# A change to a kernel

A Trainium2 kernel in raw Bass. Each change is traced through the code before it is run; then its result is given, and at the end why.

## The inputs

The reference program's inputs, by name, type and shape:

~~~text
L0_attn_hidden_states: float32 [4, 512, 1024]
L0_attn_Wq: float32 [1024, 1024]
L0_attn_Wk: float32 [1024, 1024]
L0_attn_Wv: float32 [1024, 1024]
L0_attn_Wo: float32 [1024, 1024]
L0_ffn_weight: float32 [1024, 1024]
L0_ffn_bias: float32 [1024]
L0_ffn_gate_w: float32 [8, 1024]
L0_ffn_in_channel_scale: float32 [8, 1024]
L0_ffn_out_channel_scale: float32 [8, 1024]
~~~

## The kernel

This version passes the check below. Parts that the changes do not touch are left out, as marked.

~~~python
from contextlib import ExitStack
import concourse.bass as bass
from concourse import mybir
F32 = mybir.dt.float32
F32R = mybir.dt.float32r
ALU = mybir.AluOpType
ACT = mybir.ActivationFunctionType
AX = mybir.AxisListType
P = 128
BATCH, SEQ, EMBED = 4, 512, 1024
KT = EMBED // P
QT = SEQ // P
HEADS, HEAD_DIM = 16, 64
PAIRS = HEADS // 2
EXPERTS = 8
HALF = EMBED // 2
LN_EPS = 1e-5
STEPS = 2 * 2 * PAIRS
# ... lines 19 to 21 left out
PHI, PLO = 0, 1
SCORE_BANKS = (((3, 0),), ((2, 0), (0, 384)), ((1, 0),))
PT_BANKS = (((0, 0),), ((1, 0), (3, 384)), ((2, 0),))
PT_WIDTH = (512, 512, 256)
P_COL = {3: 0, 2: 512, 0: 896, 1: 1024}
# ... lines 27 to 37 stand in the diff
def ffn_block(nc, block, io, keep, xn, xn_store, z_store):
    with ExitStack() as ctx:
        def sb(name, shape, dt):
            return ctx.enter_context(nc.sbuf_tensor(name, shape, dt))
        def psum(name, shape, dt=F32):
            return ctx.enter_context(nc.psum_tensor(name, shape, dt))
        sem = keep["sem"]
        x_tiles, xn_full, xs_full = keep["x_tiles"], keep["xn_full"], keep["xs_full"]
        X_SLOT = (0, 1, 2, 5, 3, 4, 0, 1, 2, 5, 3, 4, 0, 1, 2, 5)
        x_slots = [x_tiles[:, i, :] for i in range(3)] + [keep["w_stage"][:, i, :] for i in range(3)]
        x_tile = [x_slots[slot] for slot in X_SLOT]
# ... lines 49 to 51 left out
        logit_t = sb("ff_logit_t", [2 * EXPERTS, SEQ], F32)
# ... lines 53 to 100 left out
        def _(sp):
            def load(n):
# ... lines 103 to 106 left out
                sp.dma_start(x_tile[n], io["x"][n * P:(n + 1) * P, :]).then_inc(x_in[slot], 16)
            def load_rows(t):
                sp.dma_start(weight_row(t), io["weight_t"][t * P:(t + 1) * P, :]).then_inc(w_in[t], 16)
            def load_table(c):
                sp.dma_start(chan_rows[:, c, :], (io["in_scale"], io["out_scale"])[c]).then_inc(chan_in_sem[c], 16)
            def store_xn(j):
                sp.wait_ge(x_lo, 8 * (j + 1))
                sp.dma_start(xn_store[j, :, 0, :, :], raw(xn[j][PHI][:])).then_inc(xn_out[j], 16)
                sp.dma_start(xn_store[j, :, 1, :, :], raw(xn[j][PLO][:])).then_inc(xn_out[j], 16)
            def store_z(n):
                sp.wait_ge(z_add, n + 1)
                sp.dma_start(z_store[n * P:(n + 1) * P, :], z[:, n % 2, :]).then_inc(z_out[n % 2], 16)
            load(0)
            load(1)
            sp.dma_start(gate_raw[:].rearrange("p k e -> p (k e)"), io["gate_t"]).then_inc(gate_in, 16)
# ... lines 122 to 132 left out
            sp.dma_start(keep["bias"][:], io["bias"].rearrange("(a n) -> a n", a=1).to_broadcast([P, EMBED])).then_inc(bias_in, 16)
            for n in range(6, 10):
                load(n)
            sp.sem_inc(keep["xn_ok"], 2 * PAIRS)
            for j in range(BATCH):
# ... lines 138 to 145 left out
                if j == 2:
                    sp.wait_ge(x_tr, 2 * BATCH * QT)
                    for m, w in enumerate(("wq", "wk", "wv")):
                        rows = w_rows[:, m, :].rearrange("p (k n) -> p k n", k=KT)
                        sp.dma_start(rows, io[w].rearrange("(k p) n -> p k n", p=P)[:, :, 0:P]).then_inc(keep["w_in"][m], 16)
                if j == BATCH - 1:
                    for k in range(2):
                        wait_xs_low(sp, len(ROUNDS) - 1, KT - 2 + k)
                    sp.dma_start(keep["rope"][:], io["rope"].rearrange("c p n -> p c n")).then_inc(keep["rope_in"], 16)
# ... lines 155 to 159 left out
        def _(pe):
# ... lines 161 to 173 left out
            def gate(r, tiles=range(QT)):
                hi, lo = xn[r % 2]
                cols = slice(tiles[0] * P, (tiles[-1] + 1) * P)
                pe.wait_ge(x_lo, 2 * (QT * r + tiles[-1] + 1))
                if r >= 1:
                    pe.wait_ge(route_sb, r)
                for k in range(KT):
                    pe.matmul(small_ps[0:2 * EXPERTS, cols], keep["gate_t"][:, k, :], hi[:, k, cols], start=(k == 0), stop=False)
                    last = pe.matmul(small_ps[0:2 * EXPERTS, cols], keep["gate_t"][:, k, :], lo[:, k, cols],
                                     start=False, stop=(k == KT - 1))
                if tiles[-1] == QT - 1:
                    last.then_inc(gate_mm, 1)
# ... lines 186 to 259 left out
            for j in range(BATCH):
                more = j + 1 < BATCH
# ... lines 262 to 296 left out
        def _(act):
# ... lines 298 to 300 left out
            def gate_w_high():
                act.wait_ge(gate_in, 16)
                act.activation(keep["gate_t"][:, :, 0:EXPERTS], gate_raw[:], ACT.Copy).then_inc(gate_w_hi, 1)
# ... lines 304 to 330 left out
            def route_exp(r):
                count = ROUNDS[r][2] - ROUNDS[r][1]
# ... lines 333 to 388 left out
            for j in range(BATCH):
                more = j + 1 < BATCH
# ... lines 391 to 430 left out
        def _(dve):
            chain = [0]
            roots = [0]
            def then(ins):
                chain[0] += 1
                ins.then_inc(ln_a, 1)
                dve.wait_ge(ln_a, chain[0])
            def gate_w_low():
                dve.wait_ge(gate_w_hi, 1)
                dve.tensor_tensor(keep["gate_t"][:, :, EXPERTS:2 * EXPERTS], gate_raw[:],
                                  raw(keep["gate_t"][:, :, 0:EXPERTS]), ALU.subtract).then_inc(tables, 1)
            def ln_tile(n, t):
                slot = X_SLOT[n + t]
                dve.wait_ge(x_in[slot], 16 * X_SLOT[:n + t + 1].count(slot))
# ... lines 445 to 447 left out
            def ln_moments(last, count):
# ... lines 449 to 452 left out
                dve.tensor_scalar(ln[:, 0, 0:count], moments[:, 0:count, 1], LN_EPS, None, ALU.add).then_inc(ln_var, 1)
# ... lines 454 to 465 left out
            def ln_apply(n, t):
                dve.tensor_scalar(x_tile[n + t], x_tile[n + t], moments[:, t, 0:1], ln[:, 6, t:t + 1],
                                  ALU.subtract, ALU.mult).then_inc(normed, 1)
# ... lines 469 to 475 left out
            def x_low(n):
                j, t = divmod(n, QT)
                tok = slice(t * P, (t + 1) * P)
                for b in range(2):
                    dve.wait_ge(x_full, 2 * n + b + 1)
                    ks = slice(4 * b, 4 * b + 4)
                    dve.tensor_tensor(xn[j % 2][PLO][:, ks, tok], x_bank(n, b), raw(xn[j % 2][PHI][:, ks, tok]),
                                      ALU.subtract).then_inc(x_lo, 1)
            def router(r):
                count = ROUNDS[r][2] - ROUNDS[r][1]
# ... lines 486 to 490 left out
                dve.tensor_tensor(rt, rt, rm[:, 0, :].unsqueeze(2).to_broadcast(wide), ALU.subtract).then_inc(shifted, 1)
# ... lines 492 to 501 left out
                for c in (32, 96):
                    dve.tensor_tensor(route4[:, 0:count, c:c + EXPERTS], rt, raw(route4[:, 0:count, 0:EXPERTS]),
                                      ALU.subtract).then_inc(route_ok, 1)
            def scale(r, ks):
                toks = tokens(r)
                for k in ks:
# ... lines 508 to 510 left out
                    dve.tensor_tensor(xs_full[:, k % 2, toks],
                                      tr_ps[:, k % 2, :, :].rearrange("p a b -> p (a b)")[:, 0:toks.stop - toks.start],
                                      xn_full[:, k, toks], ALU.mult).then_inc(scaled, 1)
            def chan_low(c):
                table = keep[("chan_in", "chan_out")[c]]
                dve.wait_ge(chan_hi, c + 1)
                dve.tensor_tensor(table[64:P, :], chan_rows[64:P, c, :], raw(table[64:P, :]), ALU.subtract).then_inc(chan_lo, 1)
            def z_scale(n):
# ... lines 519 to 522 left out
                dve.tensor_tensor(z[:, n % 2, :].rearrange("p (a b) -> p a b", a=2), z_ps[n % 2][:], out_sc[:],
                                  ALU.mult).then_inc(z_mul, 1)
# ... lines 525 to 549 left out
            for j in range(BATCH):
                more = j + 1 < BATCH
# ... lines 552 to 578 left out
        def _(pool):
# ... lines 580 to 585 left out
            def z_bias(n):
                pool.wait_ge(z_mul, n + 1)
                pool.tensor_tensor(z[:, n % 2, :], z[:, n % 2, :], keep["bias"][:], ALU.add).then_inc(z_add, 1)
# ... lines 589 to 592 left out
            pool.memset(raw(route4[:]), 0.0).then_inc(route_zero, 1)
# ... lines 594 to 601 left out
            for j in range(1, BATCH):
# ... lines 603 to 605 left out
                for t in range(3):
                    z_bias(n + t)
                    if j == BATCH - 1:
                        pool.wait_ge(keep["w_high"], t + 1)
                        pool.tensor_tensor(keep["w_lo"][t][:].rearrange("p k n -> p (k n)"), w_rows[:, t, :],
                                           raw(keep["w_hi"][t][:]).rearrange("p k n -> p (k n)"), ALU.subtract)\
# ... lines 612 to 616 left out
def attention_block(nc, block, io, keep, xn, xn_store, z_store, att_store, out):
    with ExitStack() as ctx:
        def sb(name, shape, dt):
            return ctx.enter_context(nc.sbuf_tensor(name, shape, dt))
        def psum(name, shape):
            return ctx.enter_context(nc.psum_tensor(name, shape, F32))
        sem = keep["sem"]
        w_raw = [keep["w_stage"][:, m, :].rearrange("p (k n) -> p k n", k=KT) for m in range(3)]
        w_hi, w_lo = keep["w_hi"], keep["w_lo"]
        rope = keep["rope"]
# ... lines 627 to 658 stand in the diff
        zeroed = sem("at_zeroed")
        projected = sem("at_projected")
        rot_read, rot_a, rot_done = sem("at_rot_read"), sem("at_rot_a"), sem("at_rot_done")
        high_done, qk_ready = sem("at_high_done"), sem("at_qk_ready")
        v_copied, v_tr, v_high, v_ready = sem("at_v_copied"), sem("at_v_tr"), sem("at_v_high"), sem("at_v_ready")
        scored, maxed, expd = sem("at_scored"), sem("at_maxed"), sem("at_expd")
        causal_ok, seen = sem("at_causal_ok"), sem("at_seen")
        inverted, normed = sem("at_inverted"), sem("at_normed")
        pt_tr, pt_high, pt_ready = sem("at_pt_tr"), sem("at_pt_high"), sem("at_pt_ready")
        pv_done, half_copied, merged = sem("at_pv_done"), sem("at_half_copied"), sem("at_merged")
        att_out = [sem(f"at_att_out{p}") for p in range(2)]
        wo_in, wo_high = [sem(f"at_wo_in{i}") for i in range(3)], sem("at_wo_high")
        wo_low_pool, wo_low_dve = sem("at_wo_low_pool"), sem("at_wo_low_dve")
        att_in, xz_in = [sem(f"at_att_in{p}") for p in range(2)], [sem(f"at_xz_in{p}") for p in range(2)]
# ... lines 673 to 683 stand in the diff
            else:
                engine.wait_ge(wo_low_pool, k + 1 - sum(d < k for d in WO_ON_DVE))
        def loop(engine, step):
            step(0, 0, 0)
            step(0, 1, 1)
            with engine.Fori(1, STEPS // 2) as i:
# ... lines 690 to 692 left out
        def _(sp):
            def load_weights(idx, pair):
                for m in range(3):
                    if not isinstance(idx, int) or idx >= 1:
                        sp.wait_ge(w_ready[m], idx)
                    sp.dma_start(w_raw[m], w_dram[m][:, :, bass.ts(pair, P)]).then_inc(w_in[m], 16)
            def store(a, parity):
                sp.wait_ge(merged, 2 * a + 2)
                sp.dma_start(att_store[a], att_t[parity][:]).then_inc(att_out[parity], 16)
# ... lines 702 to 708 left out
            for b in range(2):
                sp.wait_ge(projected, 3 * (2 * PAIRS - 2 + b) + 3)
                for part in (PHI, PLO):
                    sp.dma_start(raw(xn[b][part][:]), xn_store[b, :, part, :, :]).then_inc(xn_in, 16)
                sp.wait_ge(xn_in, 32 * (b + 1))
                sp.sem_inc(xn_ok, 1 if b == 0 else 2 * PAIRS - 1)
            store(2 * PAIRS - 3, 1)
            store(2 * PAIRS - 2, 0)
            with sp.Fori(PAIRS + 1, 2 * PAIRS) as idx:
                load_weights(idx, idx - PAIRS)
                store(2 * idx - 3, 1)
                store(2 * idx - 2, 0)
            def load_wo(k):
                if k < 3:
                    sp.wait_ge(w_ready[k], 2 * PAIRS)
                else:
                    wait_wo(sp, k - 3)
                sp.dma_start(wo_raw[:, k % 3, :], io["wo"][k * P:(k + 1) * P, :]).then_inc(wo_in[k % 3], 16)
            att_view = att_store.rearrange("(f h b) p n -> f b p h n", f=2, h=PAIRS)
            def load_att(n):
                half, b = divmod(n // QT, 2)
# ... lines 730 to 736 stand in the diff
                  .then_inc(att_in[n % 2], 16)
# ... lines 738 to 748 stand in the diff
            load_wo(3)
            sp.wait_ge(rot_done, 2 * STEPS - 1)
            load_att(0)
            load_wo(4)
            load_wo(5)
            sp.wait_ge(rot_done, 2 * STEPS)
# ... lines 755 to 773 stand in the diff
        def _(pe):
            def project(i, s, b, m, ks=range(KT)):
                bank = (0, 1, 0)[m]
                if ks[0] == 0:
                    if b == 0:
# ... lines 779 to 783 left out
                    elif later(s, 1):
                        pe.wait_ge((v_copied, v_ready)[m], s)
                hi, lo = xn[b]
                for k in ks:
                    last = split_matmuls(pe, proj_ps[bank][:], (w_hi[m][:, k, :], w_lo[m][:, k, :]), (hi[:, k, :], lo[:, k, :]),
                                         first=(k == 0), final=(k == KT - 1))
                if ks[-1] == KT - 1:
                    last.then_inc(projected, 1)
            def v_transposes(s):
# ... lines 793 to 796 left out
                last.then_inc(v_tr, 1)
            def scores(a, h, parity):
                n = 2 * a + h
                pe.wait_ge(qk_ready, 2 * a + 2)
                if not later(a, 2):
                    pe.wait_ge(zeroed, 4)
                for bank, tiles in enumerate(SCORE_BANKS):
# ... lines 804 to 811 left out
                    last.then_inc(scored, 1)
            def prob_transposes(n, h, uses):
                if uses[0] == 0:
                    pe.wait_ge(normed, n + 1)
                for u in uses:
# ... lines 817 to 826 left out
                    last.then_inc(pt_tr, 1)
            def values(a, n, h, parity):
# ... lines 829 to 831 left out
                if later(n, 1):
                    pe.wait_ge(merged, n)
                for kt in range(QT):
                    v = v_hl[parity][:, kt, 2 * h:2 * h + 2, :].rearrange("p a d -> p (a d)")
                    cols = slice(PT_COL[kt], PT_COL[kt] + (QT - kt) * P)
# ... lines 837 to 863 left out
            def output(n, p, o, ks, first=False, final=False):
                for k in ks:
                    if first:
                        wait_wo(pe, k)
                    cols = slice(o * HALF, (o + 1) * HALF)
                    last = split_matmuls(pe, y_ps[p][o][:], (w_hi[p][:, k, :], w_lo[p][:, k, :]),
                                         (wo_part[k][PHI][:, cols], wo_part[k][PLO][:, cols]), first=(k == 0), final=(k == KT - 1))
                if o == 1 and ks[-1] == KT - 1:
                    last.then_inc(y_mm, 1)
# ... lines 873 to 886 left out
            output(0, 0, 0, range(5, 6), first=True)
# ... lines 888 to 890 left out
            output(0, 0, 0, range(6, 7), first=True)
            output(0, 0, 1, range(6, 7))
            prob_transposes(2 * s - 1, 1, (2,))
            output(0, 0, 0, range(7, 8), first=True)
            output(0, 0, 1, range(7, 8))
            values(s - 1, 2 * s - 1, 1, 1)
            pe.wait_ge(att_split, 2)
            for o in range(2):
                output(1, 1, o, range(KT))
            def output_tile(n, p):
                pe.wait_ge(att_split, n + 1)
# ... lines 902 to 910 stand in the diff
                act.wait_ge(w_in[m], 16 * idx + 16)
                if not isinstance(idx, int) or idx >= 1:
                    act.wait_ge(projected, 3 * (2 * idx - 1) + m + 1)
                act.activation(w_hi[m][:], w_raw[m], ACT.Copy).then_inc(w_high, 1)
            def q_high(s, b):
                act.wait_ge(rot_done, 2 * s + 1)
                if later(s, 2):
                    act.wait_ge(scored, 6 * (s - 1))
                for h, rows in enumerate(pair_rows):
                    last = act.activation(q_st[b][h][rows, :], rotated[0][rows, :], ACT.Copy)
                last.then_inc(high_done, 1)
            def k_high(s, b, h):
                act.wait_ge(rot_done, 2 * s + 2)
                for dup in pair_rows:
                    last = act.activation(k_hh[b][h][dup, :], rotated[1][pair_rows[h], :], ACT.Copy)
                if h == 1:
                    last.then_inc(high_done, 1)
            def v_copy(s):
                act.wait_ge(projected, 3 * s + 3)
                if later(s, 1):
                    act.wait_ge(v_tr, s)
                act.activation(v_t[:], proj_ps[0][:], ACT.Copy).then_inc(v_copied, 1)
            def v_hi(a, parity):
                act.wait_ge(v_tr, a + 1)
                if later(a, 2):
                    act.wait_ge(pv_done, 2 * a - 2)
                act.activation(v_hl[parity][:, :, 0:4:3, :], proj_ps[1][:].rearrange("p (t h d) -> p t h d", t=QT, h=2),
                               ACT.Copy).then_inc(v_high, 1)
            def exps(n, h, banks=(0, 1, 2)):
                for bank in banks:
                    tiles = SCORE_BANKS[bank]
                    act.wait_ge(maxed, 3 * n + bank + 1)
                    if bank == 0 and later(n, 2):
                        act.wait_ge(pt_tr, 3 * n - 3)
                    for t, col in tiles:
                        width = (t + 1) * P
                        last = act.activation(prob[h][:, P_COL[t]:P_COL[t] + width], score_ps[bank][:, col:col + width],
                                              ACT.Exp, scale=-1.0, bias=neg_max[h][:, t:t + 1], accum_out=row_sum[h][:, t:t + 1])
                    last.then_inc(expd, 1)
            def pt_hi_parts(n, h, uses=(0, 1, 2)):
                for u in uses:
                    act.wait_ge(pt_tr, 3 * n + u + 1)
                    if u == 0 and later(n, 2):
                        act.wait_ge(pv_done, n - 1)
                    act.activation(pt_hi[h][:, 512 * u:512 * u + PT_WIDTH[u]], pt_ps[u % 2][:, 0:PT_WIDTH[u]],
                                   ACT.Copy).then_inc(pt_high, 1)
            def copy_low_half(n, h):
                act.wait_ge(pv_done, n + 1)
                if later(n, 1):
                    act.wait_ge(merged, n)
                act.activation(low_half[pair_rows[h], :], out_ps[pair_rows[1 - h], :], ACT.Copy).then_inc(half_copied, 1)
            def wo_hi(k):
                act.wait_ge(wo_in[k % 3], 16 * (k // 3 + 1))
# ... lines 964 to 970 stand in the diff
                act.wait_ge(att_in[p], 8 * (n - p) + 16)
                act.activation(w_hi[p][:].rearrange("p k n -> p (k n)"), att_raw[:, p, :], ACT.Copy).then_inc(att_high, 1)
            def silu(n, p):
                act.wait_ge(xz_in[p], 16 * (n - p) + 32)
                act.activation(z_tile[:, p, :], z_tile[:, p, :], ACT.Silu).then_inc(silu_done, 1)
            def step(i, s, b):
                if later(s, 1):
                    v_hi(s - 1, 1 - b)
                if later(s, 2):
                    pt_hi_parts(2 * s - 3, 1, (2,))
                    copy_low_half(2 * s - 3, 1)
                if later(s, 1):
# ... lines 983 to 1034 left out
            s = STEPS
# ... lines 1036 to 1043 left out
            exps(2 * s - 1, 1, (0, 1))
            pt_hi_parts(2 * s - 2, 0, (2,))
            exps(2 * s - 1, 1, (2,))
            wo_hi(7)
            copy_low_half(2 * s - 2, 0)
# ... lines 1049 to 1060 stand in the diff
                dve.wait_ge(projected, 3 * s + c + 1)
                if later(s, 1):
                    dve.wait_ge(rot_done, 2 * s + c - 1)
                dve.tensor_tensor(turned[c][:], proj_ps[c][:], rope[:, 2 * c, :], ALU.mult)
                dve.stream_shuffle(swapped[c][:], proj_ps[c][:], swap_mask).then_inc(rot_read, 1)
            def q_low(s, b):
                dve.wait_ge(high_done, 2 * s + 1)
                for h, rows in enumerate(pair_rows):
                    last = dve.tensor_tensor(q_st[b][h][pair_rows[1 - h], :], rotated[0][rows, :], raw(q_st[b][h][rows, :]),
                                             ALU.subtract)
                last.then_inc(qk_ready, 1)
            def k_low(s, b):
                dve.wait_ge(high_done, 2 * s + 2)
                for h, rows in enumerate(pair_rows):
                    last = dve.tensor_tensor(k_l0[b][h][rows, :], rotated[1][rows, :], raw(k_hh[b][h][rows, :]), ALU.subtract)
                last.then_inc(qk_ready, 1)
            def v_low(a, parity):
                dve.wait_ge(v_high, a + 1)
                dve.tensor_tensor(v_hl[parity][:, :, 1:3, :], proj_ps[1][:].rearrange("p (t h d) -> p t h d", t=QT, h=2),
                                  raw(v_hl[parity][:, :, 0:4:3, :]), ALU.subtract).then_inc(v_ready, 1)
            def maxima(n, h, banks=(0, 1, 2)):
                for bank in banks:
                    tiles = SCORE_BANKS[bank]
                    dve.wait_ge(scored, 3 * n + bank + 1)
# ... lines 1085 to 1091 left out
            def normalise(n, h):
                dve.wait_ge(expd, 3 * n + 3)
                dve.reciprocal(inv_sum[h][:], row_sum[h][:]).then_inc(inverted, 1)
                dve.wait_ge(inverted, n + 1)
                for t in (1, 0, 2, 3):
                    part = prob[h][:, P_COL[t]:P_COL[t] + (t + 1) * P]
                    last = dve.tensor_scalar(part, part, inv_sum[h][:, t:t + 1], None, ALU.mult)
                last.then_inc(normed, 1)
            def pt_low_parts(n, h, uses=(0, 1, 2)):
                for u in uses:
                    dve.wait_ge(pt_high, 3 * n + u + 1)
                    cols = slice(512 * u, 512 * u + PT_WIDTH[u])
                    dve.tensor_tensor(pt_lo[h][:, cols], pt_ps[u % 2][:, 0:PT_WIDTH[u]], raw(pt_hi[h][:, cols]),
                                      ALU.subtract).then_inc(pt_ready, 1)
            def merge(a, n, h, parity):
                dve.wait_ge(half_copied, n + 1)
                if h == 0 and later(a, 2):
                    dve.wait_ge(att_out[parity], 16 * ((a - parity) // 2))
                rows = pair_rows[h]
                dve.tensor_tensor(att_t[parity][rows, :], out_ps[rows, :], low_half[rows, :], ALU.add).then_inc(merged, 1)
# ... lines 1112 to 1135 left out
            for p in range(2):
                dve.memset(raw(k_l0[p][0][HEAD_DIM:P, :]), 0.0).then_inc(zeroed, 1)
                dve.memset(raw(k_l0[p][1][0:HEAD_DIM, :]), 0.0).then_inc(zeroed, 1)
            def wo_lo(k):
                dve.wait_ge(wo_high, k + 1)
                dve.tensor_tensor(wo_part[k][PLO], wo_raw[:, k % 3, :], raw(wo_part[k][PHI]), ALU.subtract).then_inc(wo_low_dve, 1)
# ... lines 1142 to 1154 left out
                wo_lo(3)
                pt_low_parts(2 * s - 2, 0, (2,))
                normalise(2 * s - 1, 1)
                k_low(s, b)
                pt_low_parts(2 * s - 1, 1, (0, 1))
# ... lines 1160 to 1174 stand in the diff
            with dve.Fori(1, STEPS // 2 - 1) as i:
                step(i, 2 * i, 0)
                step(i, 2 * i + 1, 1)
            i = STEPS // 2 - 1
            step(i, 2 * i, 0)
            last_step(2 * i + 1, 1)
            s = STEPS
# ... lines 1182 to 1189 left out
            pt_low_parts(2 * s - 2, 0, (0,))
            maxima(2 * s - 1, 1, (1, 2))
            pt_low_parts(2 * s - 2, 0, (1, 2))
            normalise(2 * s - 1, 1)
            merge(s - 1, 2 * s - 2, 0, 1)
# ... lines 1195 to 1205 stand in the diff
                pool.wait_ge(rot_read, 2 * s + c + 1)
                pool.tensor_tensor(swapped[c][:], swapped[c][:], rope[:, 2 * c + 1, :], ALU.mult).then_inc(rot_a, 1)
                pool.wait_ge(rot_a, 2 * s + c + 1)
                if later(s, 1):
                    pool.wait_ge(qk_ready, 2 * s + c - 1)
                pool.tensor_tensor(rotated[c][:], swapped[c][:], turned[c][:], ALU.add).then_inc(rot_done, 1)
            def weights_low(idx, m):
                pool.wait_ge(w_high, 3 * idx + m + 1)
                pool.tensor_tensor(w_lo[m][:], w_raw[m], raw(w_hi[m][:]), ALU.subtract).then_inc(w_ready[m], 1)
            def wo_lo(k):
                pool.wait_ge(wo_high, k + 1)
                pool.tensor_tensor(wo_part[k][PLO], wo_raw[:, k % 3, :], raw(wo_part[k][PHI]), ALU.subtract).then_inc(wo_low_pool, 1)
            def att_lo(n, p):
                pool.wait_ge(att_high, n + 1)
                pool.tensor_tensor(w_lo[p][:].rearrange("p k n -> p (k n)"), att_raw[:, p, :],
                                   raw(w_hi[p][:]).rearrange("p k n -> p (k n)"), ALU.subtract).then_inc(att_split, 1)
# ... lines 1222 to 1239 left out
            pool.memset(causal[:], 0.0).then_inc(causal_ok, 1)
            pool.wait_ge(causal_ok, 1)
            diagonal = causal[:, SEQ - P:SEQ]
# ... lines 1243 to 1247 left out
            with pool.Fori(1, STEPS // 2 - 1) as i:
                step(i, 2 * i, 0)
                step(i, 2 * i + 1, 1)
            i = STEPS // 2 - 1
            step(i, 2 * i, 0)
            last_step(2 * i + 1, 1)
# ... lines 1254 to 1262 stand in the diff
    io = {"x": x.rearrange("b s e -> (b s) e"), "wq": wq, "wk": wk, "wv": wv, "wo": wo, "weight_t": weight_t, "bias": bias,
          "gate_t": gate_t, "in_scale": in_scale, "out_scale": out_scale, "rope": rope}
    xn_store = nc.dram_tensor("xn_store", (2, P, 2, KT, SEQ), F32, kind="Internal").ap()
    z_store = nc.dram_tensor("z_store", (BATCH * SEQ, EMBED), F32, kind="Internal").ap()
    att_store = nc.dram_tensor("att_store", (STEPS, P, SEQ), F32, kind="Internal").ap()
    with ExitStack() as whole:
        def sb(ctx, name, shape, dt):
            return ctx.enter_context(nc.sbuf_tensor(name, shape, dt))
        def sem(name):
            return whole.enter_context(nc.semaphore(name))
        block = whole.enter_context(nc.Block())
        keep = {"sem": sem, "ident": sb(whole, "ident", [P, P], F32), "ident_r": sb(whole, "ident_r", [P, P], F32R),}
        with ExitStack() as with_xn:
            keep["w_stage"] = sb(with_xn, "w_stage", [P, 3, EMBED], F32)
            keep["z"] = sb(with_xn, "z", [P, 2, EMBED], F32)
# ... lines 1278 to 1281 left out
            keep["w_hi"] = [sb(with_xn, f"w_hi{m}", [P, KT, P], F32R) for m in range(3)]
            keep["w_lo"] = [sb(with_xn, f"w_lo{m}", [P, KT, P], F32R) for m in range(3)]
# ... lines 1284 to 1288 left out
            xn = [[sb(with_xn, f"xn0_{part}", [P, KT, SEQ], F32R) for part in ("hi", "lo")]]
            with ExitStack() as opening:
                keep["weight_rows"] = sb(opening, "weight_rows", [P, KT, EMBED], F32)
            xn.append([sb(with_xn, f"xn1_{part}", [P, KT, SEQ], F32R) for part in ("hi", "lo")])
# ... lines 1293 to 1309 left out
def laid_out(name, array):
# ... lines 1311 to 1315 left out
    elif name in ('L0_ffn_in_channel_scale', 'L0_ffn_out_channel_scale'):
        rows = np.zeros((4, 32, EMBED), array.dtype)
# ... lines 1318 to 1338 left out
~~~

## The check

Each version is built for the chip and then run in the instruction-level simulator with its race detector on. The run must end, and the outputs must be finite and agree with the reference within bounds. A version can fail by a data race, a semaphore race, a deadlock, NaN or inf, wrong values, a read of memory that it has not written, or a refusal by the build. The simulator fills memory that was never written with NaN and refuses most reads of bytes that still belong to an earlier tile.

## Change 1, to the kernel above

~~~diff
--- before.py
+++ after.py
@@ -27,11 +27,11 @@
 PT_COL = {0: 0, 1: 512, 3: 896, 2: 1024}
 def raw(ap):
     return ap.bitcast(F32)
-def split_matmuls(pe, out, hi_lo_stationary, hi_lo_moving, first=True, final=True):
+def split_matmuls(pe, out, hi_lo_stationary, hi_lo_moving, first=True, final=True, reopened=False):
     (sh, sl), (mh, ml) = hi_lo_stationary, hi_lo_moving
-    pe.matmul(out, sh, mh, start=first, stop=False)
-    pe.matmul(out, sh, ml, start=False, stop=False)
-    return pe.matmul(out, sl, mh, start=False, stop=final)
+    pe.matmul(out, sh, mh, start=first, stop=False, skip_group_check=reopened)
+    pe.matmul(out, sh, ml, start=False, stop=False, skip_group_check=reopened)
+    return pe.matmul(out, sl, mh, start=False, stop=final, skip_group_check=reopened)
 ROUNDS = tuple((j, 0, QT) for j in range(BATCH))
 def round_of(tile):
     return tile // QT
@@ -627,32 +627,41 @@
         turning = sb("at_turning", [P, 2, 2, SEQ], F32)
         swapped = [turning[:, 0, c, :] for c in range(2)]
         turned = [turning[:, 1, c, :] for c in range(2)]
-        rotated = [sb(f"at_rotated{c}", [P, SEQ], F32) for c in range(2)]
-        v_t = sb("at_v_t", [P, SEQ], F32)
-        qk = sb("at_qk", [P, 2, 6, SEQ], F32R)
-        q_st, k_hh, k_l0 = ([[qk[:, p, c + h, :] for h in range(2)] for p in range(2)] for c in (0, 2, 4))
-        v_hl = [sb(f"at_v_hl{p}", [P, QT, 4, HEAD_DIM], F32R) for p in range(2)]
-        neg_max = [sb(f"at_neg_max{h}", [P, QT], F32) for h in range(2)]
-        row_sum = [sb(f"at_row_sum{h}", [P, QT], F32) for h in range(2)]
-        inv_sum = [sb(f"at_inv_sum{h}", [P, QT], F32) for h in range(2)]
-        prob = [sb(f"at_prob{h}", [P, 1280], F32) for h in range(2)]
-        pt_hi = [sb(f"at_pt_hi{h}", [P, 1280], F32R) for h in range(2)]
-        pt_lo = [sb(f"at_pt_lo{h}", [P, 1280], F32R) for h in range(2)]
-        low_half = sb("at_low_half", [P, SEQ], F32)
-        att_t = [sb(f"at_att_t{p}", [P, SEQ], F32) for p in range(2)]
-        causal = sb("at_causal", [P, SEQ], F32)
+        with ExitStack() as loop_only:
+            def lsb(name, shape, dt):
+                return loop_only.enter_context(nc.sbuf_tensor(name, shape, dt))
+            rotated = [lsb(f"at_rotated{c}", [P, SEQ], F32) for c in range(2)]
+            v_t = lsb("at_v_t", [P, SEQ], F32)
+            qk = lsb("at_qk", [P, 2, 6, SEQ], F32R)
+            q_st, k_hh, k_l0 = ([[qk[:, p, c + h, :] for h in range(2)] for p in range(2)] for c in (0, 2, 4))
+            v_hl = [lsb(f"at_v_hl{p}", [P, QT, 4, HEAD_DIM], F32R) for p in range(2)]
+            neg_max = [lsb(f"at_neg_max{h}", [P, QT], F32) for h in range(2)]
+            row_sum = [lsb(f"at_row_sum{h}", [P, QT], F32) for h in range(2)]
+            inv_sum = [lsb(f"at_inv_sum{h}", [P, QT], F32) for h in range(2)]
+            prob = [lsb(f"at_prob{h}", [P, 1280], F32) for h in range(2)]
+            pt_hi = [lsb(f"at_pt_hi{h}", [P, 1280], F32R) for h in range(2)]
+            pt_lo = [lsb(f"at_pt_lo{h}", [P, 1280], F32R) for h in range(2)]
+            low_half = lsb("at_low_half", [P, SEQ], F32)
+            att_t = [lsb(f"at_att_t{p}", [P, SEQ], F32) for p in range(2)]
+            causal = lsb("at_causal", [P, SEQ], F32)
+        sum_b = sb("at_sum_b", [P, 2, EMBED], F32)
+        wo_sum = [[sb(f"at_wo_sum{t}_{part}", [P, QT, HALF], F32R) for part in ("hi", "lo")] for t in range(4)]
+        a22 = sb("at_a22", [P, 2, HALF], F32R)
+        partial = sb("at_partial", [P, 3, HALF], F32)
         wo_raw = keep["w_stage"]
         wo_part = [[xn[k // 4][part][:].rearrange("p k n -> p (k n)")[:, (k % 4) * EMBED:(k % 4 + 1) * EMBED]
                     for part in (PHI, PLO)] for k in range(KT)]
         att_raw = rope[:].rearrange("p (a b) n -> p a (b n)", a=2)
         x_tile = keep["z"]
         z_tile = turning[:].rearrange("p a b n -> p a (b n)")
-        y_tile = [prob[p][:, 0:EMBED] for p in range(2)]
+        wo_rows = [sum_b, keep["w_stage"][:, 0:2, :]]
+        att_sum = keep["w_stage"][:, 0:2, :].rearrange("p a (b n) -> p (a b) n", b=2)
         proj_ps = [psum(f"at_proj{i}", [P, SEQ]) for i in range(2)]
         score_ps = [psum(f"at_score{i}", [P, SEQ]) for i in range(3)]
         pt_ps = [psum(f"at_pt{i}", [P, SEQ]) for i in range(2)]
         out_ps = psum("at_out", [P, SEQ])
         y_ps = [proj_ps, score_ps[0:2]]
+        banks = [(pt_ps[0], pt_ps[1], out_ps), (proj_ps[0], proj_ps[1], score_ps[0])]
         w_in = keep["w_in"]
         w_high, w_ready, rope_in = keep["w_high"], keep["w_ready"], keep["rope_in"]
         xn_in, xn_ok = sem("at_xn_in"), keep["xn_ok"]
@@ -673,11 +682,32 @@
         att_high, att_split, y_mm = sem("at_att_high"), sem("at_att_split"), sem("at_y_mm")
         silu_done, y_mul, y_add = sem("at_silu_done"), sem("at_y_mul"), sem("at_y_add")
         y_out = [sem(f"at_y_out{p}") for p in range(2)]
+        rows_in, wo_sums, wo_sum_high = [sem(f"at_rows_in{c}") for c in range(2)], sem("at_wo_sums"), sem("at_wo_sum_high")
+        sum_low_dve, sum_low_pool = sem("at_sum_low_dve"), sem("at_sum_low_pool")
+        att_sums, op_high, op_low_dve, op_low_pool = sem("at_att_sums"), sem("at_op_high"), sem("at_op_low_dve"), sem("at_op_low_pool")
+        product_done, partial_ok, block_read, block_done = (sem("at_product_done"), sem("at_partial_ok"), sem("at_block_read"),
+                                                            sem("at_block_done"))
+        block_a = sem("at_block_a")
         w_dram = [io[w].rearrange("(k p) n -> p k n", p=P) for w in ("wq", "wk", "wv")]
         pair_rows = (slice(0, HEAD_DIM), slice(HEAD_DIM, 2 * HEAD_DIM))
         swap_mask = [i ^ 1 for i in range(32)]
         WO_ON_DVE = (3, 5, 7)
         TILES = BATCH * QT
+        PLAIN = 4
+        ROUNDS_W = (TILES - PLAIN) // 2
+        A11, A12, S2, S1, S3, S4, A22 = range(7)
+        T1, T2, T3, T4 = range(4)
+        SUM_ORDER = (S1, S3, S2, S4)
+        def operand(op):
+            if op == A22:
+                return [a22[:, part, :].rearrange("p (k n) -> p k n", k=QT) for part in range(2)]
+            pair, half = ((2, 0), (2, 1), (0, 0), (0, 1), (1, 0), (1, 1))[op]
+            return [w[pair][:, QT * half:QT * (half + 1), :] for w in (w_hi, w_lo)]
+        def att_rows(op):
+            tile, half = {A11: (0, 0), A12: (0, 1), A22: (1, 1)}[op]
+            return att_raw[:, tile, half * HALF:(half + 1) * HALF]
+        def flat(ap):
+            return ap.rearrange("p k n -> p (k n)")
         def wait_wo(engine, k):
             if k in WO_ON_DVE:
                 engine.wait_ge(wo_low_dve, WO_ON_DVE.index(k) + 1)
@@ -730,7 +760,12 @@
                 if n % (TILES // 2) == 0:
                     for p in range(2):
                         sp.wait_ge(att_out[p], 16 * PAIRS * (half + 1))
-                if n >= 2:
+                if n >= PLAIN + 2:
+                    q = (n - PLAIN) // 2 - 1
+                    if n % 2 == 0:
+                        sp.wait_ge(att_sums, 4 * (q + 1))
+                    sp.wait_ge(op_low_pool, 3 * q + (2, 3)[n % 2])
+                elif n >= 2:
                     sp.wait_ge(att_split, n - 1)
                 tok = slice((n % QT) * P, (n % QT + 1) * P)
                 sp.dma_start(att_raw[:, n % 2, :].rearrange("p (h n) -> p h n", h=PAIRS), att_view[half, b][:, :, tok])\
@@ -738,11 +773,31 @@
             def tile_rows(n):
                 m = (n + TILES // 2) % TILES
                 return slice(m * P, (m + 1) * P)
-            def load_xz(n):
+            def load_z(n):
                 if n >= 2:
                     sp.wait_ge(y_add, n - 1)
+                sp.dma_start(z_tile[:, n % 2, :], z_store[tile_rows(n), :]).then_inc(xz_in[n % 2], 16)
+            def load_x(n):
+                if n >= 2:
+                    sp.wait_ge(y_out[n % 2], 16 * (n // 2))
                 sp.dma_start(x_tile[:, n % 2, :], io["x"][tile_rows(n), :]).then_inc(xz_in[n % 2], 16)
-                sp.dma_start(z_tile[:, n % 2, :], z_store[tile_rows(n), :]).then_inc(xz_in[n % 2], 16)
+            def store_y(n):
+                sp.wait_ge(y_add, n + 1)
+                sp.dma_start(out[tile_rows(n), :], x_tile[:, n % 2, :]).then_inc(y_out[n % 2], 16)
+            def load_rows(k):
+                if k == 0:
+                    sp.wait_ge(qk_ready, 2 * STEPS)
+                    sp.wait_ge(v_tr, STEPS)
+                    sp.wait_ge(scored, 6 * STEPS - 6)
+                elif k == 1:
+                    wait_wo(sp, 6)
+                    wait_wo(sp, 7)
+                else:
+                    sp.wait_ge(sum_low_dve, 2 * (k - 1))
+                    sp.wait_ge(sum_low_pool, 2 * (k - 1))
+                for half in range(2):
+                    rows = slice((QT * half + k) * P, (QT * half + k + 1) * P)
+                    sp.dma_start(wo_rows[k % 2][:, half, :], io["wo"][rows, :]).then_inc(rows_in[k % 2], 16)
             for k in range(3):
                 load_wo(k)
             store(STEPS - 3, 1)
@@ -755,19 +810,46 @@
             load_att(1)
             for p in range(2):
                 sp.wait_ge(keep["z_out"][p], 16 * (TILES // 2))
-            load_xz(0)
+            load_z(0)
+            load_x(0)
             load_wo(6)
-            load_xz(1)
+            load_z(1)
+            load_x(1)
             load_wo(7)
+            load_rows(0)
             store(STEPS - 2, 0)
+            load_rows(1)
             store(STEPS - 1, 1)
-            for n in range(TILES):
-                if n + 2 < TILES:
+            load_att(2)
+            load_rows(2)
+            store_y(0)
+            load_z(2)
+            load_att(3)
+            load_x(2)
+            store_y(1)
+            load_z(3)
+            load_x(3)
+            load_rows(3)
+            load_att(4)
+            load_att(5)
+            store_y(2)
+            load_z(4)
+            load_x(4)
+            store_y(3)
+            load_z(5)
+            for n in range(PLAIN, TILES, 2):
+                more = n + 2 < TILES
+                if more:
                     load_att(n + 2)
-                sp.wait_ge(y_add, n + 1)
-                sp.dma_start(out[tile_rows(n), :], y_tile[n % 2]).then_inc(y_out[n % 2], 16)
-                if n + 2 < TILES:
-                    load_xz(n + 2)
+                    load_att(n + 3)
+                load_x(n + 1)
+                store_y(n)
+                if more:
+                    load_z(n + 2)
+                    load_x(n + 2)
+                store_y(n + 1)
+                if more:
+                    load_z(n + 3)
             for p in range(2):
                 sp.wait_ge(y_out[p], 16 * (TILES // 2))
         @block.tensor
@@ -902,9 +984,52 @@
                 pe.wait_ge(y_mul, 2 * n - 2)
                 for o in range(2):
                     output(n, p, o, range(KT))
-            with pe.Fori(1, TILES // 2) as i:
-                for p in range(2):
-                    output_tile(2 * i + p, p)
+            for n in range(2, PLAIN):
+                output_tile(n, n % 2)
+            def wo_block(k_half, o):
+                cols = slice(o * HALF, (o + 1) * HALF)
+                return [[wo_part[QT * k_half + k][part][:, cols] for k in range(QT)] for part in (PHI, PLO)]
+            def wo_sum_block(t):
+                return [[wo_sum[t][part][:, k, :] for k in range(QT)] for part in (PHI, PLO)]
+            def product(out, op, moving, first):
+                (sh, sl), (mh, ml) = operand(op), moving
+                for k in range(QT):
+                    last = split_matmuls(pe, out[:], (sh[:, k, :], sl[:, k, :]), (mh[k], ml[k]), first=(first and k == 0),
+                                         final=(k == QT - 1), reopened=not first)
+                last.then_inc(product_done, 1)
+            def strassen(q):
+                a, b, c = banks[q % 2]
+                if q == 0:
+                    pe.wait_ge(merged, 2 * STEPS)
+                elif q == 1:
+                    pe.wait_ge(y_mul, 2 * PLAIN)
+                else:
+                    pe.wait_ge(block_read, 3 * (q - 1))
+                    pe.wait_ge(block_a, q - 1)
+                pe.wait_ge(op_low_pool, 3 * q + 1)
+                product(a, A11, wo_block(0, 0), True)
+                pe.wait_ge(op_low_pool, 3 * q + 2)
+                product(b, A12, wo_block(1, 0), True)
+                pe.wait_ge(op_low_dve, 4 * q + 1)
+                pe.wait_ge(sum_low_dve, 2 * QT - 1)
+                pe.wait_ge(partial_ok, 3 * q + 1)
+                product(a, S2, wo_sum_block(T2), False)
+                pe.wait_ge(op_low_dve, 4 * q + 2)
+                pe.wait_ge(sum_low_dve, 2 * QT)
+                product(c, S1, wo_sum_block(T1), True)
+                pe.wait_ge(op_low_dve, 4 * q + 3)
+                pe.wait_ge(sum_low_pool, 2 * QT - 1)
+                pe.wait_ge(partial_ok, 3 * q + 2)
+                product(a, S3, wo_sum_block(T3), False)
+                pe.wait_ge(op_low_dve, 4 * q + 4)
+                pe.wait_ge(partial_ok, 3 * q + 3)
+                product(c, S4, wo_block(1, 1), False)
+                pe.wait_ge(op_low_pool, 3 * q + 3)
+                pe.wait_ge(sum_low_pool, 2 * QT)
+                pe.wait_ge(block_read, 3 * q + 2)
+                product(a, A22, wo_sum_block(T4), False)
+            for q in range(ROUNDS_W):
+                strassen(q)
         @block.scalar
         def _(act):
             def weights_high(idx, m):
@@ -964,7 +1089,7 @@
                 act.wait_ge(projected, 3 * (STEPS - 1 + k // 4))
                 act.activation(wo_part[k][PHI], wo_raw[:, k % 3, :], ACT.Copy).then_inc(wo_high, 1)
             def att_hi(n, p):
-                if isinstance(n, int):
+                if n < 2:
                     act.wait_ge(projected, 3 * (STEPS - 1) + n + 1)
                 else:
                     act.wait_ge(y_mm, n - 1)
@@ -1049,12 +1174,60 @@
             att_hi(1, 1)
             pt_hi_parts(2 * s - 1, 1)
             copy_low_half(2 * s - 1, 1)
+            def sums_high(k):
+                act.wait_ge(wo_sums, 4 * k + 4)
+                for t, half, o in ((T2, 1, 1), (T1, 0, 1), (T3, 0, 0), (T4, 1, 0)):
+                    act.activation(wo_sum[t][PHI][:, k, :], wo_rows[k % 2][:, half, o * HALF:(o + 1) * HALF],
+                                   ACT.Copy).then_inc(wo_sum_high, 1)
+            def op_hi(q, op):
+                if q >= 1:
+                    act.wait_ge(product_done, 7 * (q - 1) + op + 1)
+                elif op in (S2, S1):
+                    act.wait_ge(y_mm, PLAIN - 1)
+                elif op in (S3, S4):
+                    act.wait_ge(y_mm, PLAIN)
+                elif op == A22:
+                    act.wait_ge(att_out[1], 16 * 2 * PAIRS)
+                if op in (A11, A12, A22):
+                    act.wait_ge(att_in[op == A22], 16 * (PLAIN // 2 + q + 1))
+                    source = att_rows(op)
+                else:
+                    act.wait_ge(att_sums, 4 * q + 1 + SUM_ORDER.index(op))
+                    source = att_sum[:, SUM_ORDER.index(op), :]
+                act.activation(flat(operand(op)[PHI]), source, ACT.Copy).then_inc(op_high, 1)
+            def part_copy(q, which):
+                act.wait_ge(product_done, 7 * q + (1, 3, 4)[which])
+                if q >= 1:
+                    act.wait_ge(block_done, 3 * (q - 1) + (1, 3, 2)[which])
+                act.activation(partial[:, which, :], banks[q % 2][(0, 0, 2)[which]][:], ACT.Copy).then_inc(partial_ok, 1)
             silu(0, 0)
             silu(1, 1)
-            with act.Fori(1, TILES // 2) as i:
-                for p in range(2):
-                    att_hi(2 * i + p, p)
-                    silu(2 * i + p, p)
+            att_hi(2, 0)
+            act.wait_ge(merged, 2 * STEPS)
+            sums_high(0)
+            sums_high(1)
+            att_hi(3, 1)
+            silu(2, 0)
+            sums_high(2)
+            sums_high(3)
+            silu(3, 1)
+            for op in range(7):
+                op_hi(0, op)
+            for q in range(ROUNDS_W):
+                n = PLAIN + 2 * q
+                more = q + 1 < ROUNDS_W
+                part_copy(q, 0)
+                silu(n, 0)
+                silu(n + 1, 1)
+                part_copy(q, 1)
+                if more:
+                    op_hi(q + 1, A11)
+                    op_hi(q + 1, A12)
+                    op_hi(q + 1, S2)
+                part_copy(q, 2)
+                if more:
+                    for op in (S1, S3, S4, A22):
+                        op_hi(q + 1, op)
         @block.vector
         def _(dve):
             def rotate_read(s, c):
@@ -1160,15 +1333,66 @@
             def gate(n, p):
                 dve.wait_ge(y_mm, n + 1)
                 dve.wait_ge(silu_done, n + 1)
-                if later(n, 2):
-                    dve.wait_ge(y_out[p], 8 * (n - p))
-                elif n == 0:
-                    dve.wait_ge(pt_tr, 6 * STEPS)
                 for o in range(2):
                     cols = slice(o * HALF, (o + 1) * HALF)
-                    dve.tensor_tensor(y_tile[p][:, cols], y_ps[p][o][:], z_tile[:, p, cols], ALU.mult).then_inc(y_mul, 1)
+                    dve.tensor_tensor(z_tile[:, p, cols], y_ps[p][o][:], z_tile[:, p, cols], ALU.mult).then_inc(y_mul, 1)
                 dve.wait_ge(y_mul, 2 * n + 2)
-                dve.tensor_tensor(y_tile[p], y_tile[p], x_tile[:, p, :], ALU.add).then_inc(y_add, 1)
+                dve.tensor_tensor(x_tile[:, p, :], x_tile[:, p, :], z_tile[:, p, :], ALU.add).then_inc(y_add, 1)
+            def sums(k):
+                dve.wait_ge(rows_in[k % 2], 32 * (k // 2 + 1))
+                b11, b12 = (wo_rows[k % 2][:, 0, o * HALF:(o + 1) * HALF] for o in range(2))
+                b21, b22 = (wo_rows[k % 2][:, 1, o * HALF:(o + 1) * HALF] for o in range(2))
+                dve.tensor_tensor(b12, b12, b11, ALU.subtract).then_inc(wo_sums, 1)
+                dve.wait_ge(wo_sums, 4 * k + 1)
+                dve.tensor_tensor(b22, b22, b12, ALU.subtract).then_inc(wo_sums, 1)
+                dve.wait_ge(wo_sums, 4 * k + 2)
+                dve.tensor_tensor(b11, b22, b11, ALU.subtract).then_inc(wo_sums, 1)
+                dve.tensor_tensor(b21, b21, b22, ALU.subtract).then_inc(wo_sums, 1)
+            def sums_low(k):
+                for count, (t, half, o) in enumerate(((T2, 1, 1), (T1, 0, 1))):
+                    dve.wait_ge(wo_sum_high, 4 * k + count + 1)
+                    dve.tensor_tensor(wo_sum[t][PLO][:, k, :], wo_rows[k % 2][:, half, o * HALF:(o + 1) * HALF],
+                                      raw(wo_sum[t][PHI][:, k, :]), ALU.subtract).then_inc(sum_low_dve, 1)
+            def row_sums(q):
+                if q == 0:
+                    dve.wait_ge(sum_low_pool, 2 * QT)
+                for p in range(2):
+                    dve.wait_ge(att_in[p], 16 * (PLAIN // 2 + q + 1))
+                a11, a12 = (att_raw[:, 0, h * HALF:(h + 1) * HALF] for h in range(2))
+                a21, a22_raw = (att_raw[:, 1, h * HALF:(h + 1) * HALF] for h in range(2))
+                s1, s3, s2, s4 = (att_sum[:, i, :] for i in range(4))
+                dve.tensor_tensor(s1, a21, a22_raw, ALU.add).then_inc(att_sums, 1)
+                dve.tensor_tensor(s3, a11, a21, ALU.subtract).then_inc(att_sums, 1)
+                dve.wait_ge(att_sums, 4 * q + 1)
+                dve.tensor_tensor(s2, s1, a11, ALU.subtract).then_inc(att_sums, 1)
+                dve.wait_ge(att_sums, 4 * q + 3)
+                dve.tensor_tensor(s4, a12, s2, ALU.subtract).then_inc(att_sums, 1)
+            def op_low(q, op):
+                dve.wait_ge(op_high, 7 * q + op + 1)
+                hi, lo = operand(op)
+                dve.tensor_tensor(flat(lo), att_sum[:, SUM_ORDER.index(op), :], raw(flat(hi)), ALU.subtract).then_inc(op_low_dve, 1)
+            def block_out(q, which, p, o, last):
+                n = PLAIN + 2 * q + p
+                cols = slice(o * HALF, (o + 1) * HALF)
+                z, x = z_tile[:, p, cols], x_tile[:, p, cols]
+                order = (0, 2, 1).index(which)
+                dve.wait_ge(product_done, 7 * q + (2, 6, 5)[which])
+                dve.wait_ge(partial_ok, 3 * q + which + 1)
+                part = partial[:, which, :]
+                dve.tensor_tensor(part, banks[q % 2][(1, 2, 0)[which]][:], part, ALU.add).then_inc(block_read, 1)
+                dve.wait_ge(block_read, 3 * q + order + 1)
+                dve.wait_ge(silu_done, n + 1)
+                dve.tensor_tensor(z, part, z, ALU.mult).then_inc(block_done, 1)
+                dve.wait_ge(block_done, 3 * q + order + 1)
+                ins = dve.tensor_tensor(x, x, z, ALU.add)
+                if last:
+                    ins.then_inc(y_add, 1)
+            def block_21(q):
+                z, x = z_tile[:, 1, 0:HALF], x_tile[:, 1, 0:HALF]
+                dve.wait_ge(product_done, 7 * q + 7)
+                dve.tensor_tensor(z, banks[q % 2][0][:], z, ALU.mult).then_inc(block_a, 1)
+                dve.wait_ge(block_a, q + 1)
+                dve.tensor_tensor(x, x, z, ALU.add).then_inc(y_add, 1)
             dve.wait_ge(rope_in, 16)
             step(0, 0, 0)
             step(0, 1, 1)
@@ -1195,11 +1419,37 @@
             wo_lo(7)
             pt_low_parts(2 * s - 1, 1)
             merge(s - 1, 2 * s - 1, 1, 1)
+            sums(0)
+            sums_low(0)
             gate(0, 0)
+            sums(1)
+            sums_low(1)
             gate(1, 1)
-            with dve.Fori(1, TILES // 2) as i:
-                for p in range(2):
-                    gate(2 * i + p, p)
+            sums(2)
+            sums_low(2)
+            sums(3)
+            sums_low(3)
+            gate(2, 0)
+            row_sums(0)
+            op_low(0, S2)
+            op_low(0, S1)
+            gate(3, 1)
+            op_low(0, S3)
+            op_low(0, S4)
+            for q in range(ROUNDS_W):
+                more = q + 1 < ROUNDS_W
+                block_out(q, 0, 0, 0, False)
+                if more:
+                    row_sums(q + 1)
+                    op_low(q + 1, S2)
+                    op_low(q + 1, S1)
+                block_out(q, 2, 1, 1, False)
+                if more:
+                    op_low(q + 1, S3)
+                block_out(q, 1, 0, 1, True)
+                if more:
+                    op_low(q + 1, S4)
+                block_21(q)
         @block.gpsimd
         def _(pool):
             def rotate(s, c):
@@ -1254,9 +1504,25 @@
             wo_lo(4)
             wo_lo(6)
             att_lo(1, 1)
-            with pool.Fori(1, TILES // 2) as i:
-                for p in range(2):
-                    att_lo(2 * i + p, p)
+            def sums_low(k):
+                for count, (t, half) in enumerate(((T3, 0), (T4, 1))):
+                    pool.wait_ge(wo_sum_high, 4 * k + count + 3)
+                    pool.tensor_tensor(wo_sum[t][PLO][:, k, :], wo_rows[k % 2][:, half, 0:HALF], raw(wo_sum[t][PHI][:, k, :]),
+                                       ALU.subtract).then_inc(sum_low_pool, 1)
+            def op_low(q, op):
+                pool.wait_ge(op_high, 7 * q + op + 1)
+                hi, lo = operand(op)
+                pool.tensor_tensor(flat(lo), att_rows(op), raw(flat(hi)), ALU.subtract).then_inc(op_low_pool, 1)
+            att_lo(2, 0)
+            sums_low(0)
+            sums_low(1)
+            att_lo(3, 1)
+            sums_low(2)
+            sums_low(3)
+            for q in range(ROUNDS_W):
+                op_low(q, A11)
+                op_low(q, A12)
+                op_low(q, A22)
 def later(count, least):
     return not isinstance(count, int) or count >= least
 def build(nc, x, wq, wk, wv, wo, weight_t, bias, gate_t, in_scale, out_scale, rope, out):
~~~

### Trace

1. Hunks in order.
- `split_matmuls` gains `reopened`, passed as `skip_group_check`.
- The attention buffers from `rotated` to `causal` move into `loop_only`, which closes. `sum_b`, `wo_sum`, `a22` and `partial` follow it. `y_tile` goes; views `wo_rows`, `att_sum` and `banks` are added.
- New semaphores and operand helpers.
- SP: `load_att` gets new waits, `load_xz` is split, and `store_y` and `load_rows` are added in an unrolled order.
- PE: tiles 2 and 3 plain, then six rounds of seven products.
- ACT: `sums_high`, `op_hi`, `part_copy`.
- DVE: `gate` now writes `z_tile` and `x_tile`; `sums`, `row_sums`, `block_out`, `block_21` are added.
- Pool: `sums_low`, `op_low`.

2. Algebra. `sums` leaves b12-b11 = T1 at (0,1), b22-T1 = T2 at (1,1), T2-b11 = T3 at (0,0) and b21-T2 = -T4 at (1,0). Bank a takes A11·B11, then S2·T2, S3·T3 and A22·(-T4). Bank c takes S1·T1, then S4·B22. `block_out` forms b+part0 (C11), a+part2 after five products (C22) and c+part1 after six (C12); `block_21` takes a (C21). These are Winograd's equations, so the values agree.

3. Do the counts match? `product_done` rises in the order A11, A12, S2, S1, S3, S4, A22, which are indices 0 to 6. `op_hi` runs in that order both for q=0 and inside the loop, so `7 * q + op + 1` holds. `op_low_dve` rises S2, S1, S3, S4 and PE waits 4q+1 to 4q+4. `op_low_pool` rises A11, A12, A22 and PE waits 3q+1 to 3q+3. `wo_sum_high` gives T2, T1, T3, T4; DVE takes the first two and Pool the last two. All agree.

4. PSUM. Round 0 uses `pt_ps` and `out_ps` after `pe.wait_ge(merged, 2 * STEPS)`, which follows the last `pt_low_parts` and the last reads of `out_ps`. Round 1 uses `proj_ps` and `score_ps[0]` after `y_mul` 8. Round 2 waits `block_read` 3 and `block_a` 1, which is round 0. Within a round, a is reopened after `partial_ok` 3q+1 and 3q+2 and after `block_read` 3q+2, and c after 3q+3. The reopened matmuls have start false on set bits; by the Trainium skill's PSUM page they accumulate. No bank conflict is found.

5. Could the queues block each other? ACT at `att_hi(2, 0)` needs `y_mm` 1 and `load_att(2)`, which needs `att_split` 1; both come. DVE's `sums_low(0)` needs ACT's `sums_high(0)`, which needs `merged` 64, already issued on DVE. SP's `load_rows(3)` follows `store_y(1)`, which needs gate 1; that gate stands before `sums(2)` on DVE. At n=4, `load_att(7)` needs `op_low_pool` 3, and `op_hi(0, A22)` stands before the round loop. At n=6, `load_att(8)` needs `att_sums` 8, from `row_sums(1)` in round 0. At n=14 no further loads are issued. `silu(4)` waits 16*4+32 = 96, which is six transfers. No cycle.

6. Staging reuse. `load_rows(1)` overwrites `w_stage` slots 0 and 1 after `wait_wo` 6 and 7. `load_rows(2)` waits two lows on each engine, `load_rows(3)` four. `row_sums(0)` waits `sum_low_pool` 8 before writing `att_sum`. S2 and S1 overwrite pair 0 after `y_mm` 3, S3 and S4 pair 1 after 4. All closed.

7. Aliasing, in bytes per partition from the start of `loop_only`. `rotated` 0-4096, `v_t` to 6144, `qk` to 30720, `v_hl` to 38912, six small tensors of 16 bytes to 39008, `prob` to 49248, `pt_hi` to 59488, `pt_lo` to 69728, `low_half` to 71776, `att_t[0]` to 73824, `att_t[1]` to 75872, `causal` to 77920. Small padding shifts the later ones by perhaps a hundred bytes or so. The new tensors, allocated from the released start: `sum_b` 0-8192, T1 to 24576, T2 to 40960, T3 to 57344, T4 hi to 65536, T4 lo 65536-73728, `a22` to 77824, `partial` to 83968. Growth is about 6 KiB; the full total depends on allocations left out and cannot be formed.

8. `sum_b` covers `rotated`, `v_t` and `q_st[0][0]` (6144-8192). `load_rows(0)` waits `qk_ready` 64, `v_tr` 32 and `scored` 186, the last scores of an even step being n=61, 3*62=186. This closes, and it fits the layout of step 7.

9. The T tensors are written after ACT's `merged` wait, which ends all engine reads of `qk`, `v_hl`, `prob`, `pt_hi`, `pt_lo` and `low_half`. The only readers `merged` does not end are the DMAs out of `att_t`.

10. Which writes meet `att_t`? T4 lo row k=3 lies at 71680-73728, over nearly all of `att_t[0]` (71776-73824). Its writer is Pool: `pool.tensor_tensor(wo_sum[t][PLO][:, k, :], ...` in `sums_low(3)`. The reader is `store(STEPS - 2, 0)`, which is `sp.dma_start(att_store[a], att_t[parity][:]).then_inc(att_out[parity], 16)`, bringing `att_out[0]` to 256.

11. Is that store complete before Pool writes? Pool waits only `wo_sum_high` 16. That goes back to ACT, `wo_sums`, `rows_in[1]` 64 and `load_rows(3)`, whose waits are `sum_low_dve` 4 and `sum_low_pool` 4. SP issued the store earlier but never waited for it. `load_att(0)` waits `att_out` 128, the first half only; loads 1 to 5 wait none. The first printed wait for `att_out[0]` at 256 is in `load_att(8)`, issued at n=6, after round 0 has used T4. DVE's `merge` for a=30 waited 240, the earlier stores.

12. Does queue order supply it? The DMA page of the Trainium skill says completion is not FIFO per issuing engine, and an increment covers only that SDMA engine's earlier writes. The `rows_in` arrival is therefore taken as no completion wait for the store's source reads, without a check of which SDMA engines each DMA uses. The edge is missing.

13. `a22` has a related gap. `op_hi(0, A22)` has `act.wait_ge(att_out[1], 16 * 2 * PAIRS)`, which covers `att_t[1]`. The first bytes of `a22` (73728-73824) lie on the end of `att_t[0]`, and `att_out[0]` is not waited there either. `merged` does not cover these stores: DVE's `merge` raises it, and SP's `store` waits for it before it issues the DMA. `partial` meets only `causal`, whose reads are over.

14. Padding of the small tensors would have to be near 2 KiB to move `att_t[0]` clear of T4 lo, which is implausible. In time the store would probably be long over, so values would likely come right; the ordering is what seems absent.

15. Weighing: products, counts, banks and queue order hold. The forecast is a data race between the last parity-0 attention store, reading `att_t[0]`, and Pool's write of T4 lo row 3, with `a22` as a second place. A space refusal is a smaller possibility, since the total is not visible.

Verdict before the run: it fails with a data race (chance of passing: 23 in 100).

### Result

The version passed the check.

## Why change 1 passed

A near version failed with a data race:

~~~text
RaceCondition: Single-core race (core 0)
WRITE(w_stage) without proper synchronization with prior op READ(w_stage) which is Pool instruction #250, but this WRITE is only synchronized with Pool instructions through #247.
Prior Instruction I-5698 :  PL TensorTensor wait:S[at_wo_sum_high]>=15 out=[dt.float32r@at_wo_sum2_lo_set+1536:[[2048, 128], [1, 512]]] in=[dt.float32@w_stage_set:[[3072, 128], [1, 512]], dt.float32@at_wo_sum2_hi_set+1536:[[2048, 128], [1, 512]]] op=AluOpType.subtract  update:S[at_sum_low_pool]++1
[cut]
~~~

From that version to this one:

~~~diff
--- before.py
+++ after.py
@@ -1355,4 +1355,6 @@
                                       raw(wo_sum[t][PHI][:, k, :]), ALU.subtract).then_inc(sum_low_dve, 1)
             def row_sums(q):
+                if q == 0:
+                    dve.wait_ge(sum_low_pool, 2 * QT)
                 for p in range(2):
                     dve.wait_ge(att_in[p], 16 * (PLAIN // 2 + q + 1))
~~~

The place where the near version broke is the reuse of `w_stage`. `att_sum` and `wo_rows[1]` are both `keep["w_stage"][:, 0:2, :]`. In `sums_low(3)` Pool reads that tensor; in the near version DVE could meanwhile run ahead to `row_sums(0)`, which writes s1 over the half holding T3.

The near version's message fits exactly. `at_wo_sum_high>=15` is 4*3+0+3, and `at_wo_sum2_lo` at +1536 is T3, row 3. The unsynchronised write is likely the `s1` write of `row_sums(0)`; the message does not name it.

Without the added lines, `row_sums(0)` waits only `att_in` before that write. `load_att(5)` had waited `att_split` 4, that is `att_lo(3, 1)`. Counting back from #250 over the T3 read and the two of `sums_low(2)` gives #247, the limit printed.

`dve.wait_ge(sum_low_pool, 2 * QT)` waits for 8, all eight Pool low parts, so the T3 and T4 reads have finished. The rule, from the code and the message, is that an engine's write over a buffer that another engine reads needs a wait that covers that last reader; of other engines' compute, a load's arrival proves only what its issuer waited for.

Why the detector is silent on `att_t[0]` no run shows; the addresses and its treatment of DMA queue order are unprinted.

The trace in hindsight. Step 6 closed the decisive place correctly: "`row_sums(0)` waits `sum_low_pool` 8 before writing `att_sum`".

Steps 12 and 15 went wrong as a forecast; the waits that step 11 lists are read correctly. "The edge is missing" turned the DMA page's rule about the chip, that completion is not FIFO per issuing engine, into a verdict of the detector. Step 7 also took the allocator to place the new tensors from the released start in code order. The counts there recheck: T4 lo row 3 at 71680-73728, `att_t[0]` at 71776-73824, and the first printed wait for `att_out[0]` at 256 is in `load_att(8)`.

The printed code showed the later SP loads behind `rows_in`, but neither the addresses nor whether the detector credits that order; the forecast needed less certainty. Step 13's `a22` overlap with `att_t[0]` rests on the same assumptions. Both suspected accesses stand in the passing version. Whether they overlap and harm a chip was not run.

Step 5 has a false sentence that did not bear on the verdict: "At n=14 no further loads are issued". `load_x(n + 1)` does not stand under `more`, so `load_x(15)` is issued there; it waits `y_out[1]` 112, which `store_y(13)` completes and SP issued earlier, so no cycle follows.

To carry over. When a staging buffer is reused in place, trace the writer's waits back to the last reader on every engine. Keep an ordering gap that rests on an assumed address map and DMA completion rule apart from what the detector is known to report.
